# A change to a kernel

A Trainium2 kernel in raw Bass. Each change is traced through the code before it is run; then its result is given, and at the end why.

## The inputs

From the reference program:

~~~python
kernel_name = 'mk_early_fusion_embed_d1_tok_img256_r4_73974f'
~~~

The reference program's inputs, by name, type and shape:

~~~text
x: float32 [64, 64, 64, 3]
x_txt: int32 [64, 77]
L0_tok_fc0_w: float32 [3, 32]
L0_tok_fc0_b: float32 [32]
L0_tok_ln0_g: float32 [32]
L0_tok_ln0_b: float32 [32]
L0_tok_w1r: float32 [4, 32, 32, 12, 12]
L0_tok_w1i: float32 [4, 32, 32, 12, 12]
L0_tok_w2r: float32 [4, 32, 32, 12, 12]
L0_tok_w2i: float32 [4, 32, 32, 12, 12]
L0_tok_conv_w: float32 [4, 32, 32]
L0_tok_conv_b: float32 [4, 32]
L0_tok_ln_g: float32 [4, 32]
L0_tok_ln_b: float32 [4, 32]
L0_tok_fc1_w: float32 [32, 128]
L0_tok_fc1_b: float32 [128]
L0_tok_fc2_w: float32 [128, 64]
L0_tok_fc2_b: float32 [64]
L0_tok_fc3_w: float32 [64, 1]
L0_tok_fc3_b: float32 [1]
L0_txt_token_emb: float32 [8000, 64]
L0_txt_instr_emb: float32 [1024, 64]
L0_txt_arg_emb: float32 [1024, 64]
L0_txt_gamma: float32 [64]
L0_txt_beta: float32 [64]
L0_attn_W_qkv: float32 [192, 64]
L0_attn_W_proj: float32 [64, 64]
L0_attn_b_proj: float32 [64]
L0_attn_temperature: float32 [1]
L0_ffn_route_id: int32 [64]
L0_ffn_Wi: float32 [128, 64]
L0_ffn_bi: float32 [128]
L0_ffn_Wr: float32 [2, 16, 128, 128]
L0_ffn_br: float32 [2, 16, 128]
L0_ffn_Ws: float32 [2, 1, 128, 128]
L0_ffn_bs: float32 [2, 1, 128]
L0_ffn_Wo: float32 [64, 128]
L0_ffn_bo: float32 [64]
~~~

## The kernel

This version passes the check below. Parts that the changes do not touch are left out, as marked.

~~~python
import numpy as np
import concourse.bass as bass
from concourse import mybir
from contextlib import ExitStack
F32 = mybir.dt.float32
I32 = mybir.dt.int32
ALU = mybir.AluOpType
ACT = mybir.ActivationFunctionType
AX = mybir.AxisListType
IMGS, Y, X, C = 64, 64, 64, 32
PAIRS = IMGS // 2
KX, KYH = 12, 12
KY = 2 * KYH
MODES = KYH * KX
LAYERS = 4
CH = C // 2
STEM = 0
COUPLES = PAIRS // 2
TRIG = 2 * KX
EPS = 1e-5
TXT = 77
TOK = Y + TXT
# ... lines 23 to 29 stand in the diff
    eng.wait_ge(sem, value)
def waits_apart(eng, passed):
    eng.sem_inc(passed, 1)
def couple(step, i, per, pairs=2):
    for p in range(pairs):
        for j in range(per):
            step(i, p, j)
def each_step(eng, step, drain, per):
    couple(step, 0, per)
    couple(step, 1, per)
    with eng.Fori(2, COUPLES - 1) as i:
        couple(step, i, per)
    couple(step, COUPLES - 1, per)
    couple(step, COUPLES, per, drain)
def behind(i, p, j, lag, per):
    n, j = divmod(per * p + j - lag, per)
    i, p = i + n // 2, n % 2
    if isinstance(i, int) and not 0 <= i < COUPLES:
        return None
    return i, p, j
def token_network(nc, t, tokens):
    with ExitStack() as ctx:
        def sb(name, shape, dt=F32):
            return ctx.enter_context(nc.sbuf_tensor(name, shape, dt))
        def sem(name):
            return ctx.enter_context(nc.semaphore(name))
        h_dram = nc.dram_tensor("h_scratch", [PAIRS, 128, 16 * 128], F32).ap()
        g_dram = nc.dram_tensor("g_scratch", [IMGS, KY, 2, 2, 6 * CH * 2], F32).ap()
        wsb = sb("wsb", [128, MODES, 2, C])
        xsb = sb("xsb", [128, MODES, IMGS])
        hc = [sb(f"hc{p}", [128, 16, 128]) for p in range(2)]
        ho = [sb(f"ho{h}", [128, 8, 128]) for h in range(2)]
        hp = [sb(f"hp{p}", [128, 2, C, 2, 16]) for p in range(2)]
# ... lines 63 to 68 left out
        var = [sb(f"var{u}", [128, 16]) for u in range(2)]
        rstd = [sb(f"rstd{u}", [128, 16]) for u in range(2)]
# ... lines 71 to 81 stand in the diff
        gbx = sb("gbx", [128, LAYERS, 2, C])
        dyi = sb("dyi", [128, 2, 32])
# ... lines 84 to 88 left out
        cb = sb("cb", [64, LAYERS, C])
# ... lines 90 to 93 left out
        stem_gb = sb("stem_gb", [128, 4])
# ... lines 95 to 104 left out
        tstat = sb("tstat", [128, TH])
        tmhalf = sb("tmhalf", [128, TH])
        PAD = 64
        add = [a1[:, b, 0:PAD + TXT] for b in range(2)]
# ... lines 109 to 115 left out
        ps = ctx.enter_context(nc.psum_tensor("ps", [128, 8, 512], F32))
# ... lines 117 to 129 left out
        passed = sem("passed")
# ... lines 131 to 138 left out
        main_ready = sem("main_ready")
# ... lines 140 to 143 left out
        dc_ready = sem("dc_ready")
        rstd_ready = sem("rstd_ready")
        norm_ready = sem("norm_ready")
# ... lines 147 to 150 left out
        hc_ready = sem("hc_ready")
        a_psr = sem("a_psr")
        a_ready = sem("a_ready")
        x_psr = sem("x_psr")
        x_ready = sem("x_ready")
        z_psr = sem("z_psr")
        zb_ready = [sem(f"zb_ready{c}") for c in range(2)]
        zl_psr = sem("zl_psr")
        zl_ready = sem("zl_ready")
        h_out = [sem(f"h_out{h}") for h in range(2)]
        h_in = [[sem(f"h_in{p}{h}") for h in range(2)] for p in range(2)]
        gt_in = [sem(f"gt_in{p}") for p in range(2)]
        mix_ready = sem("mix_ready")
        gs_part = sem("gs_part")
        gs_ready = sem("gs_ready")
        g_out = [sem(f"g_out{n}") for n in range(ROWBUFS)]
# ... lines 167 to 178 left out
        tnorm = sem("tnorm")
        trstd_ready = sem("trstd_ready")
# ... lines 181 to 187 left out
        TNORM = 16
        NCONST = 16 * len(loads)
        NLATE = 16 * len(late_loads)
        def rank(s, g):
            return s * PAIRS + g
# ... lines 193 to 201 stand in the diff
            return tile[0:64 + 2 * TRIG].rearrange("k e (v c r) -> k c (e v) r", v=2, r=8)[:, c:c + n]
        def hp_unit(b, h, u):
            return hp[b][:, u, :, :, 8 * h:8 * h + 8].rearrange("p c v r -> p (c v) r")
        @block.sync
        def _(sp):
# ... lines 207 to 220 left out
            def load_w(s, i):
                if not (isinstance(i, int) and i == 0 and isinstance(s, int) and s == 0):
                    sp.wait_ge(w_cent, s * COUPLES + i)
                    waits_apart(sp, passed)
                sp.dma_start(wsb[:, bass.ds(i * WCH, WCH)], t["w"][bass.ds(s, 1), :, bass.ds(i * WCH, WCH)]
                             .rearrange("a p m s c -> (a p) m s c")).then_inc(w_in, 16)
            def h_half(g, h):
                return h_dram[bass.ds(g, 1), :, 1024 * h:1024 * h + 1024].rearrange("a p n -> (a p) n")
            def store_h(s, g, h):
# ... lines 230 to 236 stand in the diff
                for c in range(2):
# ... lines 238 to 243 stand in the diff
                    if p == 0 and h == 0:
                        load_w(0, i)
                    if h == 1 and (nxt := behind(i, p, 0, -4, 2)):
                        sp.wait_ge(main_ready, 2 * rank(0, g) + 2)
                        waits_apart(sp, passed)
# ... lines 249 to 303 stand in the diff
                            waits_apart(sp, passed)
# ... lines 305 to 311 stand in the diff
                        waits_apart(sp, passed)
                        for m in range(2):
                            for k in range(2):
                                for u in range(2):
                                    row = 32 * (2 * k + u)
# ... lines 317 to 321 left out
                    if isinstance(i, int) and i == COUPLES - 1 and p == 0 and h == 0:
                        sp.wait_ge(tnorm, TNORM)
# ... lines 324 to 331 stand in the diff
                sp.wait_ge(tok_out[p], 128 * COUPLES)
        @block.tensor
        def _(pe):
# ... lines 335 to 346 left out
            def widen(s, b, g, h):
# ... lines 348 to 359 left out
            def conv(s, b, g, h):
# ... lines 361 to 368 left out
                for r in range(8):
                    for u in range(2):
                        for m in range(2):
                            k = slice(64 * u, 64 * u + 64)
                            last = nc.tensor.matmul(main_ps(s, h, u)[64 * m:64 * m + 64, r:512:8],
                                                    hc[b][k, 8 * h + r, 64 * m:64 * m + 64], cwl[k],
                                                    start=False, stop=True, skip_group_check=True,
                                                    tile_position=(64 * u, 64 * m))
                last.then_inc(main_ready, 1)
            def modes(z, b, k, col):
                for c in range(2):
                    for u in range(2):
                        rows = slice(64 * c, 64 * c + 64)
                        last = nc.tensor.matmul(z[c][64 * u:64 * u + 2 * TRIG, 32 * col:32 * col + 32],
                                                gt[b][rows, :, :, :, k].rearrange("k m x s -> k (m x s)"), dyi[rows, u, :],
                                                start=True, stop=True, tile_position=(64 * c, 64 * u))
                return last
# ... lines 386 to 392 stand in the diff
                if end == 16:
                    last.then_inc(z_psr, 1)
            def i1_last(b, g, h, e):
                if h == 0 and e == 0:
                    pe.wait_ge(gt_ready, rank(LAYERS, g) - PAIRS + 1)
                if isinstance(g, int):
                    at_least(pe, zl_ready, 8 * g + 4 * h + 2 * e)
                waits_apart(pe, passed)
# ... lines 401 to 403 left out
            def turn(s, b, g, h, k):
# ... lines 405 to 422 left out
            def f1(s, b, g, j):
# ... lines 424 to 428 left out
                for k in range(8):
                    for a in range(2):
                        for u in range(2):
                            row = 64 * a + 32 * u
# ... lines 433 to 437 left out
            def f2(s, b, g, m):
# ... lines 439 to 449 left out
            def stem():
                def step(i, p, h):
# ... lines 452 to 458 left out
                    if old:
                        f1(STEM, old[1], 2 * old[0] + old[1], 2 * old[2] + 1)
                    if c := behind(i, p, h, 5, 2):
# ... lines 462 to 520 stand in the diff
                at_least(pe, a2_ready, n)
                pe.wait_ge(zl_ready, batches_before(g, h, k))
# ... lines 523 to 539 left out
            def fc3_rows(g, h):
                pe.wait_ge(a2_ready, 4 * g + 2 * h + 2)
                at_least(pe, hst_ready, 2 * g + h)
                for k in range(2):
                    for u in range(2):
                        row = 32 * (2 * k + u)
# ... lines 546 to 548 left out
            def loaded_last(b, g):
                return 8 * (g - b) + 16 + 16 * (LAYERS - 1) * PAIRS * (1 - b)
            def last_pass(s):
# ... lines 552 to 557 stand in the diff
                        if k == 0 and (d := where(i, p, h, 3)):
                            fc3_rows(*d)
                        if k == 1 and behind(i, p, h, 0, 2):
# ... lines 561 to 566 left out
                        if c:
                            turn_last(*c, k)
# ... lines 569 to 580 stand in the diff
            pe.wait_ge(zl_ready, 8)
            last_pass(LAYERS)
        @block.scalar
        def _(act):
            act.wait_ge(const_in, NCONST)
            act.wait_ge(consts_ready, CONSTS)
            def square(s, g, h, u):
                q = 2 * rank(s, g) + h
                act.wait_ge(main_ready, q + 1)
# ... lines 590 to 596 left out
            def gelu(s, g, h, u):
                if u == 0 and h == 0:
                    act.wait_ge(a_psr, 4 * rank(s, g))
                if u == 0 and h == 1:
                    act.wait_ge(t_ready, 4 * rank(s, g))
                act.wait_ge(zt_ready, 4 * (rank(s, g) - PAIRS) + 2 * h + u + 1)
                nc.scalar.activation(hp_unit(0, h, u), zt[h][:, u].rearrange("p (n r) -> p n r", r=8), ACT.Gelu
                                     ).then_inc(hp_ready, 1)
            def hc_copy(s, g, h, k):
                if k == 0:
                    at_least(act, h_out[h], 16 * rank(s, g))
                act.wait_ge(t_ready, 4 * rank(s, g) + 2 * h + k + 1)
                dst = ho[h][:, 4 * k:4 * k + 4].rearrange("p a n -> p (a n)")
                if s is STEM:
                    nc.scalar.activation(dst, t_mid, ACT.Identity, bias=stem_gb[:, 1:2], scale=stem_gb[:, 0:1]).then_inc(hc_ready, 1)
                else:
                    nc.scalar.copy(dst, t_mid).then_inc(hc_ready, 1)
            def stem_root(g, h):
                act.wait_ge(var_ready, 4 * g + 2 * h + 2)
                nc.scalar.activation(root[h][:], sums[h][:], ACT.Sqrt).then_inc(root_ready, 1)
            def affine(g, h, k):
# ... lines 618 to 624 stand in the diff
            def z_copy(s, g):
                act.wait_ge(z_psr, rank(s, g) - PAIRS + 1)
                nc.scalar.copy(z_part(zb[0], CH, CH), z_mid[1][0:64 + 2 * TRIG].rearrange("k (c e n) -> k c e n", c=CH, e=2)
                               ).then_inc(zb_ready[1], 1)
            def x_copy(s, g):
                act.wait_ge(x_psr, rank(s, g) + 1)
                dst, src = xsb[:, :, bass.ds(2 * g, 2)], x_ps.rearrange("p (m k) -> p k m", m=2)
                if s is STEM:
                    nc.scalar.activation(dst, src, ACT.Copy, scale=stem_gb[:, 2:3]).then_inc(x_ready, 1)
                else:
                    nc.scalar.copy(dst, src).then_inc(x_ready, 1)
            def gt_part1(s, g, c):
                if c == 0:
                    act.wait_ge(gt_in[0], 32 * (rank(s, g) - PAIRS + 1))
                src, dst = gt[0][64 * c:64 * c + KY], gt[0][64 * c + 32:64 * c + 32 + KY]
                nc.scalar.copy(dst[:, :, :, 0, :], src[:, :, :, 1, :])
                last = nc.scalar.mul(dst[:, :, :, 1, :], src[:, :, :, 0, :], -1.0)
                if c == 1:
                    last.then_inc(gt_ready, 1)
            def stem():
                def step(i, p, h):
                    g, t, old = 2 * i + p, where(i, p, h, 2), behind(i, p, h, 3, 2)
                    if behind(i, p, h, 0, 2):
# ... lines 648 to 704 stand in the diff
            def gelu1(g, h, k):
# ... lines 706 to 709 left out
            def gelu2(g, h, k):
                act.wait_ge(f2_psr, 4 * g + 2 * h + k + 1)
                at_least(act, f3_psr, 2 * g + h)
                nc.scalar.activation(a2[k][:], f2_ps, ACT.Gelu, bias=fc2b[:]).then_inc(a2_ready, 1)
            def last_pass(s):
# ... lines 715 to 726 left out
                each_step(act, step, 2, 2)
# ... lines 728 to 739 stand in the diff
            last_pass(LAYERS)
        @block.vector
        def _(dve):
            def text_rows():
                n = 0
                def link(*ins):
# ... lines 746 to 760 left out
                link(v.tensor_tensor(args, pos, top[b][:, PAD:], ALU.subtract))
                for half in range(2):
# ... lines 763 to 782 stand in the diff
            def text_end(n):
                v, wide = nc.vector, [128, TH, 64]
                if n == 0:
                    dve.wait_ge(trstd_ready, 1)
                    v.tensor_tensor(emb[:], emb[:], tstat[:].unsqueeze(2).to_broadcast(wide), ALU.mult).then_inc(tnorm, 1)
                if n == 1:
                    dve.wait_ge(tnorm, TNORM - 2)
                    v.tensor_tensor(emb[:], emb[:], txt_gb[:, 0:1, :].to_broadcast(wide), ALU.mult).then_inc(tnorm, 1)
                if n == 2:
                    dve.wait_ge(tnorm, TNORM - 1)
                    v.tensor_tensor(emb[:], emb[:], txt_gb[:, 1:2, :].to_broadcast(wide), ALU.add).then_inc(tnorm, 1)
# ... lines 794 to 866 left out
            def gain(s, g, h, u):
                z = zt[h][:, u].rearrange("p (c n) -> p c n", c=C)
                dve.wait_ge(norm_ready, 4 * rank(s, g) + 2 * h + u + 1)
                nc.vector.tensor_tensor(z, z, channels(s, 0).unsqueeze(2).to_broadcast([128, C, 16]), ALU.mult
                                        ).then_inc(gain_ready, 1)
            def bias(s, g, h, u):
                z = zt[h][:, u].rearrange("p (c n) -> p c n", c=C)
                dve.wait_ge(gain_ready, 4 * rank(s, g) + 2 * h + u + 1)
                nc.vector.tensor_tensor(z, z, channels(s, 1).unsqueeze(2).to_broadcast([128, C, 16]), ALU.add
                                        ).then_inc(zt_ready, 1)
            def z_copy(s, g):
                dve.wait_ge(z_psr, rank(s, g) - PAIRS + 1)
                nc.vector.tensor_copy(z_part(zb[0], 0, CH), z_mid[0][0:64 + 2 * TRIG].rearrange("k (c e n) -> k c e n", c=CH, e=2)
                                      ).then_inc(zb_ready[0], 1)
# ... lines 881 to 886 left out
            def gt_part1(b, g):
                dve.wait_ge(gt_in[b], 16 * (g - b) + 32 + 32 * (LAYERS - 1) * PAIRS * (1 - b))
                for c in range(2):
                    src, dst = gt[b][64 * c:64 * c + KY], gt[b][64 * c + 32:64 * c + 32 + KY]
                    nc.vector.tensor_copy(dst[:, :, :, 0, :], src[:, :, :, 1, :])
                    last = nc.vector.tensor_scalar(dst[:, :, :, 1, :], src[:, :, :, 0, :], -1.0, None, ALU.mult)
                last.then_inc(gt_ready, 1)
            def w_sum(s, i):
                dve.wait_ge(w_in, 16 * (COUPLES * s + i + 1))
                if not (isinstance(i, int) and i == 0 and s is STEM):
                    dve.wait_ge(w_cent, COUPLES * s + i)
                nc.vector.tensor_reduce(wmean[:], wsb[:, bass.ds(i * WCH, WCH)],
                                        axis=AX.X, op=ALU.add).then_inc(w_mean, 1)
            def stem():
                def step(i, p, h):
# ... lines 902 to 911 left out
                    if p == 0 and h == 1 and here:
                        w_sum(STEM, i)
                for i in range(2):
                    couple(step, i, 2)
# ... lines 916 to 961 stand in the diff
                        out_copy(*d, 1 - p if h else p)
                    if c:
                        normalise(s, *c, 1)
# ... lines 965 to 979 left out
            def out_copy(g, h, b):
                dve.wait_ge(f3_psr, 2 * g + h + 1)
# ... lines 982 to 1011 stand in the diff
                    z_copy_last(0, 0, h, e)
            gt_part1(1, 1)
            last_pass(LAYERS)
        @block.gpsimd
        def _(pool):
# ... lines 1017 to 1020 left out
            def rstds(s, g, h, u):
                pool.wait_ge(var_ready, 4 * rank(s, g) + 2 * h + u + 1)
                nc.gpsimd.tensor_tensor(rstd[u][:], var[u][:], mhalf[:], ALU.pow).then_inc(rstd_ready, 1)
            def w_centre(s, i):
                k = COUPLES * s + i
                chunk = wsb[:, bass.ds(i * WCH, WCH)]
# ... lines 1027 to 1029 left out
                waits_apart(pool, passed)
# ... lines 1031 to 1033 left out
                                        ALU.subtract).then_inc(w_sub, 1)
                pool.wait_ge(w_sub, 2 * k + 2)
# ... lines 1036 to 1049 stand in the diff
                    if i == 1:
# ... lines 1051 to 1058 stand in the diff
                                                       if at.start <= c < at.stop][0]
                    nc.gpsimd.indirect_dma_start(
                        out=dst, out_offset=None, in_=t[("token_emb", "instr_emb", "arg_emb")[k]],
# ... lines 1062 to 1070 stand in the diff
HEADS, HD = 8, 8
HID, EXPERTS = 128, 16
QPAD = 160
assert 3 * BLK == TOK and KEY0[2] + KEYS == TOK
def attention_and_experts(nc, t, tokens, out):
    with ExitStack() as ctx:
        def sb(name, shape, dt=F32):
            return ctx.enter_context(nc.sbuf_tensor(name, shape, dt))
        def sem(name):
            return ctx.enter_context(nc.semaphore(name))
# ... lines 1081 to 1127 left out
        ps = ctx.enter_context(nc.psum_tensor("pst", [128, 8, 512], F32))
# ... lines 1129 to 1622 left out
    out["stem_gb"] = np.stack([np.tile(np.repeat(sg, 2), 2), np.tile(np.repeat(sb_, 2), 2), np.tile(np.repeat(sg, 2), 2),
                               np.concatenate([np.stack([sb_, zero[0:C]], axis=1).reshape(64), zero])], axis=1)
# ... lines 1625 to 1696 left out
~~~

## The check

Each version is built for the chip and then run in the instruction-level simulator with its race detector on. The run must end, and the outputs must be finite and agree with the reference within bounds. A version can fail by a data race, a semaphore race, a deadlock, NaN or inf, wrong values, a read of memory that it has not written, or a refusal by the build. The simulator fills memory that was never written with NaN and refuses most reads of bytes that still belong to an earlier tile.

## Change 1, to the kernel above

~~~diff
--- before.py
+++ after.py
@@ -23,7 +23,7 @@
 TH = (TXT + 1) // 2
 GATHERS = 8
 WCH = MODES // COUPLES
-ROWBUFS = 4
+ROWBUFS = 6
 def at_least(eng, sem, value):
     if isinstance(value, int) and value <= 0:
         return
@@ -71,11 +71,11 @@
         mhalf = sb("mhalf", [128, 16])
         sums, root, inv, step = ([sb(f"{n}{h}", [128, 2, 16]) for h in range(2)] for n in ("sums", "root", "inv", "step"))
         wmean = sb("wmean", [128, WCH, 2])
-        gs = [sb(f"gs{n}", [2 * IMGS, 2, KX // 2, 2, CH]) for n in range(ROWBUFS)]
+        gs = [sb(f"gs{n}", [128, 2, KX // 2, 2, CH]) for n in range(ROWBUFS)]
         xin = [sb(f"xin{p}", [128, 2, 128]) for p in range(2)]
         a1 = sb("a1", [128, 4, 512])
         a2 = [sb(f"a2{k}", [128, 2, 512]) for k in range(2)]
-        hst = [wsb[:, 16 * p:16 * p + 16].rearrange("p m s c -> p (m s c)") for p in range(2)]
+        hst = [hp[p][:].rearrange("p u c v r -> p (u c v r)")[:, 0:1024] for p in range(2)]
         ident = sb("ident", [128, 128])
         d1 = sb("d1", [128, 2, 2 * KX, 2])
         cy = sb("cy", [128, KY])
@@ -193,9 +193,59 @@
         def where(i, p, h, lag):
             c = behind(i, p, h, lag, 2)
             return c and (2 * c[0] + c[1], c[2])
-        def stored(eng, s, r):
-            if r >= ROWBUFS:
-                eng.wait_ge(g_out[r % ROWBUFS], 32 * (KY // ROWBUFS * (s - 1) + r // ROWBUFS))
+        def mix_number(s, half):
+            return 2 * (s - 1) + half
+        def stored(eng, s, half, e):
+            uses = 2 * mix_number(s, half) + e // ROWBUFS
+            at_least(eng, g_out[e % ROWBUFS], 64 * uses)
+        def stored_all(eng, s, half):
+            for n in range(ROWBUFS):
+                eng.wait_ge(g_out[n], 128 * (mix_number(s, half) + 1))
+                waits_apart(eng, passed)
+        def mix_banks(s, half):
+            if isinstance(s, int) and half == 0 and s == 1:
+                return 5, 4, 7
+            if isinstance(s, int) and half == 1 and s == LAYERS:
+                return 2, 3, 4, 5
+            return 4, 5, 6, 7
+        def with_mix(eng, step, drain, mix):
+            couple(step, 0, 2)
+            couple(step, 1, 2)
+            with eng.Fori(2, COUPLES - 1) as i:
+                couple(step, i, 2)
+            couple(step, COUPLES - 1, 2)
+            mix()
+            couple(step, COUPLES, 2, drain)
+        def near(s, g, n):
+            if isinstance(g, int) and not 0 <= g + n < PAIRS:
+                if isinstance(s, int) and (g + n < 0 and s == 1 or g + n >= PAIRS and s == LAYERS - 1):
+                    return None
+                return (s - 1, g + n + PAIRS) if g + n < 0 else (s + 1, g + n - PAIRS)
+            return s, g + n
+        def layer_stream(eng, step, mix):
+            def body(s):
+                with eng.Fori(2, 8) as g:
+                    step(s, g)
+                mix(s, 1)
+                with eng.Fori(8, 14) as g:
+                    step(s, g, g - 8)
+                step(s, 14, 6)
+                with eng.Fori(15, 24) as g:
+                    step(s, g, g - 8)
+                mix(s + 1, 0)
+                with eng.Fori(24, 30) as g:
+                    step(s, g)
+                step(s, 30)
+                step(s, 31)
+            step(1, 0)
+            step(1, 1)
+            with eng.Fori(1, LAYERS - 1) as s:
+                body(s)
+                step(s + 1, 0)
+                step(s + 1, 1)
+            body(LAYERS - 1)
+            step(LAYERS - 1, 32)
+            step(LAYERS - 1, 33)
         def z_part(tile, c, n):
             return tile[0:64 + 2 * TRIG].rearrange("k e (c n) -> k c e n", n=16)[:, c:c + n]
         def z_part_last(tile, c, n):
@@ -230,7 +280,9 @@
                 sp.wait_ge(hc_ready, 4 * rank(s, g) + 2 * h + 2)
                 waits_apart(sp, passed)
                 sp.dma_start(h_half(g, h), ho[h][:].rearrange("p a n -> p (a n)")).then_inc(h_out[h], 16)
-            def load_h(b, g, h):
+            def load_h(b, s, g, h):
+                sp.wait_ge(h_out[h], 16 * (rank(s, g) - PAIRS + 1))
+                waits_apart(sp, passed)
                 sp.dma_start(hc[b][:, 8 * h:8 * h + 8, :].rearrange("p a n -> p (a n)"), h_half(g, h)
                              ).then_inc(h_in[b][h], 16)
             def load_gt(b, g):
@@ -238,6 +290,16 @@
                     sp.dma_start(gt[b][64 * c:64 * c + KY].rearrange("k m x s c -> k m (x s c)"),
                                  g_dram[bass.ds(2 * g, 2), :, c].rearrange("m k b n -> k m (b n)")
                                  ).then_inc(gt_in[b], 16)
+            def mix(s, half):
+                for e in range(KY // 2):
+                    sp.wait_ge(gs_ready, KY // 2 * mix_number(s, half) + e + 1)
+                    waits_apart(sp, passed)
+                    for b in range(2):
+                        for r in range(2):
+                            row = 64 * b + 32 * r
+                            sp.dma_start(g_dram[32 * half:32 * half + 32, 2 * e + r, :, b, :],
+                                         gs[e % ROWBUFS][row:row + 32].rearrange("i g x s c -> i g (x s c)")
+                                         ).then_inc(g_out[e % ROWBUFS], 16)
             def stem_step(i, p, h):
                 g = 2 * i + p
                 if behind(i, p, h, 0, 2):
@@ -249,55 +311,35 @@
                         load_x(nxt[0], nxt[1])
                 if c := where(i, p, h, 2):
                     store_h(0, *c)
-            each_step(sp, stem_step, 1, 2)
-            def between(s, final):
+            with_mix(sp, stem_step, 1, lambda: mix(1, 0))
+            def layer_step(s, g, chunk=None):
+                here, old, older = g < PAIRS if isinstance(g, int) else True, near(s, g, -1), near(s, g, -2)
+                nxt, soon = (near(s, g, 1) or (LAYERS, 0), near(s, g, 2)) if here else (None, None)
+                if here and isinstance(s, int) and s == LAYERS - 1 and isinstance(g, int) and g == 30:
+                    soon = (LAYERS, 0)
+                if chunk is not None:
+                    load_w(s, chunk)
                 for h in range(2):
-                    sp.wait_ge(h_out[h], 16 * PAIRS * s)
-                waits_apart(sp, passed)
-                for b in range(2 if final else 1):
-                    for h in range(2):
-                        load_h(b, b, h)
-                for r in range(KY):
-                    row = (s - 1) * KY + r
-                    sp.wait_ge(gs_ready, row + 1)
-                    waits_apart(sp, passed)
-                    for b in range(2):
-                        sp.dma_start(g_dram[:, r, :, b, :],
-                                     gs[r % ROWBUFS][64 * b:64 * b + IMGS].rearrange("i g x s c -> i g (x s c)")
-                                     ).then_inc(g_out[r % ROWBUFS], 16)
-                for n in range(ROWBUFS):
-                    sp.wait_ge(g_out[n], 32 * (KY // ROWBUFS) * s)
-                    waits_apart(sp, passed)
-                load_gt(0, 0)
-                if final:
-                    load_gt(1, 1)
-                else:
-                    sp.wait_ge(z_psr, (s - 1) * PAIRS + 1)
-                    waits_apart(sp, passed)
-                    load_gt(0, 1)
-            def layer_pass(s):
-                between(s, False)
+                    if here:
+                        sp.wait_ge(main_ready, 2 * rank(s, g) + h + 1)
+                        waits_apart(sp, passed)
+                        load_h(0, *nxt, h)
+                    if h == 0 and older:
+                        store_h(*older, 1)
+                    if h == 0 and old:
+                        store_h(*old, 0)
+                    if h == 1 and soon:
+                        if isinstance(g, int) and g in (14, 30):
+                            stored_all(sp, soon[0], 0 if g == 30 else 1)
+                        sp.wait_ge(z_psr, rank(s, g) + 1 - PAIRS + 1)
+                        waits_apart(sp, passed)
+                        load_gt(0, soon[1])
+            def last_pass(s):
                 def step(i, p, h):
                     g = 2 * i + p
-                    if p == 0 and h == 0 and behind(i, p, h, 0, 2):
-                        load_w(s, i)
-                    if nxt := where(i, p, h, -2):
-                        sp.wait_ge(main_ready, 2 * rank(s, g) + h + 1)
-                        waits_apart(sp, passed)
-                        load_h(0, *nxt)
-                    if h == 1 and behind(i, p, h, 0, 2) and (nxt := where(i, p, 0, -4)):
-                        sp.wait_ge(z_psr, rank(s, g) + 1 - PAIRS + 1)
-                        waits_apart(sp, passed)
-                        load_gt(0, nxt[0])
-                    if h == 0:
-                        for lag in (3, 2):
-                            if c := where(i, p, h, lag):
-                                store_h(s, *c)
-                each_step(sp, step, 2, 2)
-            def last_pass(s):
-                between(s, True)
-                def step(i, p, h):
-                    g = 2 * i + p
+                    if isinstance(i, int) and i == 0 and p == 0 and h == 1:
+                        mix(s, 1)
+                        stored_all(sp, s, 1)
                     if behind(i, p, h, 0, 2) and (nxt := where(i, p, h, -4)):
                         if h == 0:
                             sp.wait_ge(zl_psr, 4 * g + 4)
@@ -305,7 +347,7 @@
                             load_gt(p, nxt[0])
                         sp.wait_ge(main_ready, 2 * rank(s, g) + h + 1)
                         waits_apart(sp, passed)
-                        load_h(p, *nxt)
+                        load_h(p, s, *nxt)
                     if h == 0 and (c := behind(i, p, 1, 4, 2)):
                         n = 2 * c[0] + c[1]
                         sp.wait_ge(hst_ready, 2 * n + 2)
@@ -324,8 +366,17 @@
                         sp.dma_start(tokens[:, Y:Y + TH, :], emb[0:64]).then_inc(txt_out, 16)
                         sp.dma_start(tokens[:, Y + TH:TOK, :], emb[64:128, 0:TXT - TH]).then_inc(txt_out, 16)
                 each_step(sp, step, 2, 2)
-            with sp.Fori(1, LAYERS) as s:
-                layer_pass(s)
+            for h in range(2):
+                load_h(0, 1, 0, h)
+            stored_all(sp, 1, 0)
+            load_gt(0, 0)
+            sp.wait_ge(z_psr, 1)
+            waits_apart(sp, passed)
+            load_gt(0, 1)
+            layer_stream(sp, layer_step, mix)
+            load_gt(1, 1)
+            for h in range(2):
+                load_h(1, LAYERS, 1, h)
             last_pass(LAYERS)
             sp.wait_ge(txt_out, 32)
             for p in range(2):
@@ -386,7 +437,7 @@
             def i1(s, g, first, end):
                 if first == 0:
                     pe.wait_ge(gt_ready, rank(s, g) - PAIRS + 1)
-                    pe.wait_ge(x_ready, PAIRS * s if isinstance(g, int) and g < 3 else rank(s, g) - 2)
+                    pe.wait_ge(x_ready, PAIRS if isinstance(s, int) and s == 1 and isinstance(g, int) and g == 0 else rank(s, g) - 2)
                     waits_apart(pe, passed)
                 for k in range(first, end):
                     last = modes(z_mid, 0, k, k)
@@ -462,59 +513,60 @@
                         f2(STEM, c[1], 2 * c[0] + c[1], c[2])
                     if t:
                         turn(STEM, t[1], 2 * t[0] + t[1], h, 1)
-                each_step(pe, step, 3, 2)
-            def layer(s):
-                def pair(g):
-                    return None if isinstance(g, int) and not 0 <= g < PAIRS else g
-                def step(g):
-                    here, old, older, nxt = pair(g), pair(g - 1), pair(g - 2), pair(g + 1)
-                    if here is not None:
-                        widen(s, 0, here, 0)
-                    if older is not None:
-                        turn(s, 0, older, 1, 0)
-                    if here is not None:
-                        conv(s, 0, here, 0)
-                    if older is not None:
-                        turn(s, 0, older, 1, 1)
-                        f2(s, 0, older, 0)
-                    if old is not None:
-                        turn(s, 0, old, 0, 0)
-                    if older is not None:
-                        f2(s, 0, older, 1)
-                    if old is not None:
-                        turn(s, 0, old, 0, 1)
-                    if here is not None:
-                        widen(s, 0, here, 1)
-                        conv(s, 0, here, 1)
-                    for j, piece in enumerate(((0, 6), (6, 11), (11, 16), None)):
-                        if old is not None:
-                            f1(s, 0, old, j)
-                        if nxt is not None and piece:
-                            i1(s, nxt, *piece)
-                for g in range(3):
-                    step(g)
-                with pe.Fori(3, PAIRS - 1) as g:
-                    step(g)
-                for g in range(PAIRS - 1, PAIRS + 2):
-                    step(g)
-            def mix(s):
-                pe.wait_ge(x_ready, PAIRS * s)
+                def first_mix():
+                    pe.wait_ge(hc_ready, 4 * PAIRS - 4)
+                    pe.wait_ge(a_ready, 4 * PAIRS - 6)
+                    mix(1, 0)
+                with_mix(pe, step, 3, first_mix)
+            def layer_step(s, g, chunk=None):
+                here, nxt = (near(s, g, 0), near(s, g, 1)) if not isinstance(g, int) or g < PAIRS else (None, None)
+                old, older = near(s, g, -1), near(s, g, -2)
+                def of(pair, op, *rest):
+                    if pair:
+                        op(pair[0], 0, pair[1], *rest)
+                of(here, widen, 0)
+                of(older, turn, 1, 0)
+                of(here, conv, 0)
+                of(older, turn, 1, 1)
+                of(older, f2, 0)
+                of(old, turn, 0, 0)
+                of(older, f2, 1)
+                of(old, turn, 0, 1)
+                of(here, widen, 1)
+                of(here, conv, 1)
+                for j, piece in enumerate(((0, 6), (6, 11), (11, 16), None)):
+                    of(old, f1, j)
+                    if nxt and piece:
+                        i1(*nxt, *piece)
+            def layer_mix(s, half):
+                n = rank(s, 8) if half else rank(s - 1, 24)
+                pe.wait_ge(hc_ready, 4 * n - 6)
+                pe.wait_ge(a_ready, 4 * n - 4)
+                for c in range(2):
+                    pe.wait_ge(zb_ready[c], n - PAIRS + 1)
+                pe.wait_ge(x_ready, n - 2)
+                mix(s, half)
+            def mix(s, half):
+                banks, before = mix_banks(s, half), KY // 2 * mix_number(s, half)
+                pe.wait_ge(x_ready, PAIRS * (s - 1) + PAIRS // 2 * (half + 1))
                 pe.wait_ge(w_cent, COUPLES * s)
+                pe.wait_ge(dc_ready, half + 1)
+                images = slice(IMGS // 2 * half, IMGS // 2 * half + IMGS // 2)
+                for e in range(KY // 2):
+                    if e >= len(banks):
+                        pe.wait_ge(gs_ready, before + e - len(banks) + 1)
+                    waits_apart(pe, passed)
+                    for a in range(6):
+                        for r in range(2):
+                            for b in range(2):
+                                k, row, mode = slice(64 * b, 64 * b + 64), 64 * b + 32 * r, KY * a + 2 * e + r
+                                last = nc.tensor.matmul(
+                                    ps[row:row + 32, banks[e % len(banks)], 64 * a:64 * a + 64],
+                                    xsb[k, mode, images], wsb[k, mode].rearrange("k s c -> k (s c)"),
+                                    start=True, stop=True, tile_position=(64 * b, row))
+                    last.then_inc(mix_ready, 1)
+                pe.wait_ge(gs_ready, before + KY // 2)
                 waits_apart(pe, passed)
-                for r in range(KY):
-                    row = (s - 1) * KY + r
-                    if r >= ROWBUFS:
-                        pe.wait_ge(gs_ready, row - ROWBUFS + 1)
-                        waits_apart(pe, passed)
-                    for a in range(6):
-                        for b in range(2):
-                            k = slice(64 * b, 64 * b + 64)
-                            last = nc.tensor.matmul(
-                                ps[64 * b:64 * b + IMGS, r % ROWBUFS, 64 * a:64 * a + 64],
-                                xsb[k, KY * a + r, :], wsb[k, KY * a + r].rearrange("k s c -> k (s c)"),
-                                start=True, stop=True, tile_position=(64 * b, 64 * b))
-                    last.then_inc(mix_ready, 1)
-                pe.wait_ge(gs_ready, KY * s)
             def fc1_rows(g, h, k):
                 n = 4 * g + 2 * h + k
                 pe.wait_ge(hc_ready, 4 * PAIRS * LAYERS + n + 1)
@@ -552,6 +604,11 @@
                 def step(i, p, h):
                     g = 2 * i + p
                     heads, c, nxt = where(i, p, h, 2), where(i, p, h, 1), where(i, p, h, -2)
+                    if isinstance(i, int) and i == 0 and p == 0 and h == 1:
+                        pe.wait_ge(norm_ready, 4 * PAIRS * LAYERS)
+                        pe.wait_ge(hc_ready, 4 * PAIRS * LAYERS)
+                        pe.wait_ge(zb_ready[0], (LAYERS - 1) * PAIRS)
+                        mix(s, 1)
                     for k in range(2):
                         if heads:
                             fc1_rows(*heads, k)
@@ -569,12 +626,8 @@
                 each_step(pe, step, 2, 2)
             stem()
             pe.wait_ge(late_in, NLATE)
-            pe.wait_ge(dc_ready, 1)
-            with pe.Fori(1, LAYERS) as s:
-                mix(s)
-                i1(s, 0, 0, 16)
-                layer(s)
-            mix(LAYERS)
+            i1(1, 0, 0, 16)
+            layer_stream(pe, layer_step, layer_mix)
             for h in range(2):
                 for e in range(2):
                     i1_last(0, 0, h, e)
@@ -618,7 +671,7 @@
                 act.wait_ge(t_ready, 4 * rank(LAYERS, g) + 2 * h + k + 1)
                 nc.scalar.activation(ho[h][:, 4 * k:4 * k + 4].rearrange("p a n -> p (a n)"), t_last, ACT.Identity,
                                      bias=lnp[:, 1:2], scale=lnp[:, 0:1]).then_inc(hc_ready, 1)
-            def a_copy(s, b, g, j):
+            def a_copy(s, g, j, b=0):
                 act.wait_ge(a_psr, 4 * rank(s, g) + j + 1)
                 nc.scalar.copy(asb[b][:, :, 8 * j:8 * j + 8, :].rearrange("p x g s -> p g x s"),
                                a_ps.rearrange("p (g x s) -> p g x s", g=8, s=2)).then_inc(a_ready, 1)
@@ -648,57 +701,45 @@
                         square(STEM, g, h, 0)
                         square(STEM, g, h, 1)
                     if old:
-                        a_copy(STEM, old[1], 2 * old[0] + old[1], 2 * old[2])
+                        a_copy(STEM, 2 * old[0] + old[1], 2 * old[2], old[1])
                     if t:
                         hc_copy(STEM, *t, 0)
                     if behind(i, p, h, 0, 2):
                         stem_root(g, h)
                     if old:
-                        a_copy(STEM, old[1], 2 * old[0] + old[1], 2 * old[2] + 1)
+                        a_copy(STEM, 2 * old[0] + old[1], 2 * old[2] + 1, old[1])
                     if (c := where(i, p, h, 5)) and c[1] == 1:
                         x_copy(STEM, c[0])
                     if t:
                         hc_copy(STEM, *t, 1)
                 each_step(act, step, 3, 2)
-            def layer(s):
-                def even(i, p):
-                    here, old, older, nxt = (where(i, p, 0, lag) for lag in (0, 2, 4, -2))
-                    if older:
-                        hc_copy(s, older[0], 1, 0)
-                    if here:
-                        square(s, here[0], 0, 0)
-                    if older:
-                        hc_copy(s, older[0], 1, 1)
-                    if here:
-                        square(s, here[0], 0, 1)
-                    if old:
-                        gelu(s, old[0], 1, 0)
-                        hc_copy(s, old[0], 0, 0)
-                    if here and nxt:
-                        gt_part1(s, nxt[0], 0)
-                    if old:
-                        gelu(s, old[0], 1, 1)
-                        hc_copy(s, old[0], 0, 1)
-                    if older:
-                        x_copy(s, older[0])
-                    if here and nxt:
-                        gt_part1(s, nxt[0], 1)
-                def odd(i, p):
-                    here, old, nxt = (where(i, p, 0, lag) for lag in (0, 2, -2))
-                    if here:
-                        square(s, here[0], 1, 0)
-                        square(s, here[0], 1, 1)
-                    if old:
-                        for j in range(4):
-                            if j == 3 and nxt:
-                                z_copy(s, nxt[0])
-                            a_copy(s, 0, old[0], j)
-                    elif nxt:
-                        z_copy(s, nxt[0])
-                    if here:
-                        gelu(s, here[0], 0, 0)
-                        gelu(s, here[0], 0, 1)
-                each_step(act, lambda i, p, h: odd(i, p) if h else even(i, p), 2, 2)
+            def layer_step(s, g, chunk=None):
+                here, nxt = (near(s, g, 0), near(s, g, 1)) if not isinstance(g, int) or g < PAIRS else (None, None)
+                old, older = near(s, g, -1), near(s, g, -2)
+                def of(pair, op, *rest):
+                    if pair:
+                        op(*pair, *rest)
+                of(older, hc_copy, 1, 0)
+                of(here, square, 0, 0)
+                of(older, hc_copy, 1, 1)
+                of(here, square, 0, 1)
+                of(old, gelu, 1, 0)
+                of(old, hc_copy, 0, 0)
+                of(nxt, gt_part1, 0)
+                of(old, gelu, 1, 1)
+                of(old, hc_copy, 0, 1)
+                of(older, x_copy)
+                of(nxt, gt_part1, 1)
+                of(here, square, 1, 0)
+                of(here, square, 1, 1)
+                if isinstance(g, int) and g == PAIRS - 1 and nxt:
+                    conv_weights(nxt[0])
+                for j in range(4):
+                    if j == 3:
+                        of(nxt, z_copy)
+                    of(old, a_copy, j)
+                of(here, gelu, 0, 0)
+                of(here, gelu, 0, 1)
             def conv_weights(s):
                 act.wait_ge(main_ready, 2 * PAIRS * s)
                 nc.scalar.copy(cwl[:], cw[:, bass.ds(s - 1, 1)].rearrange("p a n -> p (a n)")).then_inc(cw_ready, 1)
@@ -728,12 +769,11 @@
             stem()
             act.sem_inc(hp_ready, 4 * PAIRS)
             act.wait_ge(late_in, NLATE)
-            with act.Fori(1, LAYERS) as s:
-                conv_weights(s)
-                for c in range(2):
-                    gt_part1(s, 0, c)
-                z_copy(s, 0)
-                layer(s)
+            conv_weights(1)
+            for c in range(2):
+                gt_part1(1, 0, c)
+            z_copy(1, 0)
+            layer_stream(act, layer_step, lambda s, half: None)
             conv_weights(LAYERS)
             for h in range(2):
                 act.wait_ge(h_out[h], 16 * PAIRS * LAYERS)
@@ -763,20 +803,24 @@
                     k, r, w = TH * half, slice(64 * half, 64 * half + 64), TH if half == 0 else TXT - TH
                     for m, src in enumerate((state[r, k:k + w], add[b][r, PAD + k:PAD + k + w], args[r, k:k + w])):
                         v.tensor_copy(idx[r, m, 0:w], src).then_inc(idx_ready, 1)
-            def text_norm():
-                v, wide, n = nc.vector, [128, TH, 64], 0
+            def chained(n):
                 def link(*ins):
                     nonlocal n
                     for x in ins:
                         x.then_inc(tnorm, 1)
                     n += len(ins)
                     dve.wait_ge(tnorm, n)
+                return link
+            def text_sum():
+                v, wide, link = nc.vector, [128, TH, 64], chained(0)
                 dve.wait_ge(gathered, 16 * 3 * TH)
                 for rows in (rows1, rows2):
                     link(*[v.tensor_tensor(emb[:, piece], emb[:, piece], tile, ALU.add) for piece, tile in rows])
                 link(v.tensor_reduce(tstat[:], emb[:], axis=AX.X, op=ALU.add))
                 link(v.tensor_scalar(tstat[:], tstat[:], 1.0 / 64, None, ALU.mult))
                 link(v.tensor_tensor(emb[:], emb[:], tstat[:].unsqueeze(2).to_broadcast(wide), ALU.subtract))
+            def text_squares():
+                v, link = nc.vector, chained(TNORM - 8)
                 link(*[v.tensor_tensor(tile, emb[:, piece], emb[:, piece], ALU.mult) for piece, tile in rows1])
                 link(*[v.tensor_reduce(tstat[:, piece], tile, axis=AX.X, op=ALU.add) for piece, tile in rows1])
                 link(v.tensor_scalar(tstat[:], tstat[:], 1.0 / 64, EPS, ALU.mult, ALU.add))
@@ -916,46 +960,43 @@
                 text_rows()
                 with dve.Fori(2, COUPLES) as i:
                     couple(step, i, 2)
+                constant(0)
+                mix(1, 0)
                 couple(step, COUPLES, 2, 3)
-            def layer(s):
-                def even(i, p):
-                    here, old = where(i, p, 0, 0), where(i, p, 0, 1)
-                    if old:
-                        normalise(s, *old, 0)
-                        gain(s, *old, 0)
-                        bias(s, *old, 0)
-                        normalise(s, *old, 1)
-                        gain(s, *old, 1)
-                    if here:
-                        reduce(s, *here, 0)
-                    if old:
-                        bias(s, *old, 1)
-                    if here:
-                        reduce(s, *here, 1)
-                def odd(i, p):
-                    here, old = where(i, p, 1, 0), where(i, p, 1, 1)
-                    if old:
-                        normalise(s, *old, 0)
-                        gain(s, *old, 0)
-                        bias(s, *old, 0)
-                    if here:
-                        reduce(s, *here, 0)
-                    if old:
-                        normalise(s, *old, 1)
-                    if here:
-                        reduce(s, *here, 1)
-                    if old:
-                        gain(s, *old, 1)
-                    if nxt := where(i, p, 0, -2):
-                        z_copy(s, nxt[0])
-                    if old:
-                        bias(s, *old, 1)
-                    if here and p == 0:
-                        w_sum(s, i)
-                each_step(dve, lambda i, p, h: odd(i, p) if h else even(i, p), 2, 2)
+            def constant(half):
+                dve.wait_ge(x_ready, PAIRS // 2 * (half + 1))
+                dc = xsb[:, 0, IMGS // 2 * half:IMGS // 2 * half + IMGS // 2]
+                nc.vector.tensor_scalar(dc, dc, stem_gb[:, 3:4], None, ALU.add).then_inc(dc_ready, 1)
+            def layer_step(s, g, chunk=None):
+                here, nxt = (near(s, g, 0), near(s, g, 1)) if not isinstance(g, int) or g < PAIRS else (None, None)
+                old = near(s, g, -1)
+                def of(pair, op, *rest):
+                    if pair:
+                        op(*pair, *rest)
+                of(old, normalise, 1, 0)
+                of(old, gain, 1, 0)
+                of(old, bias, 1, 0)
+                of(old, normalise, 1, 1)
+                of(old, gain, 1, 1)
+                of(here, reduce, 0, 0)
+                of(old, bias, 1, 1)
+                of(here, reduce, 0, 1)
+                of(here, normalise, 0, 0)
+                of(here, gain, 0, 0)
+                of(here, bias, 0, 0)
+                of(here, reduce, 1, 0)
+                of(here, normalise, 0, 1)
+                of(here, reduce, 1, 1)
+                of(here, gain, 0, 1)
+                of(nxt, z_copy)
+                of(here, bias, 0, 1)
+                if chunk is not None:
+                    w_sum(s, chunk)
             def last_pass(s):
                 def step(i, p, h):
                     c, nxt = where(i, p, h, 1), where(i, p, h, -2)
+                    if isinstance(i, int) and i == 0 and p == 0 and h == 1:
+                        mix(s, 1)
                     if c:
                         normalise(s, *c, 0)
                     if d := where(i, p, h, 3):
@@ -982,30 +1023,29 @@
                 if h == 0:
                     at_least(dve, tok_out[b], 64 * (g - b))
                 nc.vector.tensor_scalar(hst[b][:, 512 * h:512 * h + 512], f3_ps, fc3b[:], None, ALU.add).then_inc(hst_ready, 1)
-            def mix(s):
-                for r in range(KY):
-                    stored(dve, s, r)
-                    dve.wait_ge(mix_ready, (s - 1) * KY + r + 1)
-                    copy = nc.vector.tensor_copy(gs[r % ROWBUFS][:].rearrange("i g a s c -> i g (a s) c"),
-                                                 ps[:, r % ROWBUFS, 0:KX * C].rearrange("i (n g c) -> i g n c", g=2, c=CH))
-                    if r == 0:
+            def mix(s, half):
+                m = mix_number(s, half)
+                for e in range(KY // 2):
+                    stored(dve, s, half, e)
+                    dve.wait_ge(mix_ready, KY // 2 * m + e + 1)
+                    bank = mix_banks(s, half)[e % len(mix_banks(s, half))]
+                    copy = nc.vector.tensor_copy(gs[e % ROWBUFS][:].rearrange("i g a s c -> i g (a s) c"),
+                                                 ps[:, bank, 0:KX * C].rearrange("i (n g c) -> i g n c", g=2, c=CH))
+                    if e == 0:
                         copy.then_inc(gs_part, 1)
-                        dve.wait_ge(gs_part, s)
-                        dc = gs[0][0:IMGS, :, 0, 0, :]
-                        copy = nc.vector.tensor_tensor(dc, dc, cb[:, bass.ds(s - 1, 1), :]
+                        dve.wait_ge(gs_part, m + 1)
+                        dc = gs[0][0:IMGS // 2, :, 0, 0, :]
+                        copy = nc.vector.tensor_tensor(dc, dc, cb[0:IMGS // 2, bass.ds(s - 1, 1), :]
                                                        .rearrange("p a (g c) -> p (a g) c", g=2), ALU.add)
                     copy.then_inc(gs_ready, 1)
             stem()
-            dve.wait_ge(x_ready, PAIRS)
-            nc.vector.tensor_scalar(xsb[:, 0, :], xsb[:, 0, :], stem_gb[:, 3:4], None, ALU.add).then_inc(dc_ready, 1)
+            text_sum()
+            constant(1)
             dve.sem_inc(gain_ready, 4 * PAIRS)
-            text_norm()
             dve.wait_ge(late_in, NLATE)
-            with dve.Fori(1, LAYERS) as s:
-                mix(s)
-                z_copy(s, 0)
-                layer(s)
-            mix(LAYERS)
+            z_copy(1, 0)
+            layer_stream(dve, layer_step, mix)
+            text_squares()
             gt_part1(0, 0)
             for h in range(2):
                 for e in range(2):
@@ -1036,14 +1076,20 @@
                 waits_apart(pool, passed)
                 nc.gpsimd.tensor_tensor(chunk[:, :, 0, :], chunk[:, :, 0, :], sgn[:].unsqueeze(2).to_broadcast([128, WCH, C]),
                                         ALU.mult).then_inc(w_cent, 1)
-            def run_pass(s, final=False):
+            def layer_step(s, g, chunk=None):
+                if isinstance(g, int) and g >= PAIRS:
+                    return
+                for h in range(2):
+                    for u in range(2):
+                        rstds(s, g, h, u)
+                if chunk is not None:
+                    w_centre(s, chunk)
+            def last_pass(s):
                 def step(i, p, h):
-                    if behind(i, p, h, 0, 2):
-                        for u in range(2):
-                            rstds(s, 2 * i + p, h, u)
-                        if p == 0 and h == 1 and not final:
-                            w_centre(s, i)
-                each_step(pool, step, 0, 2)
+                    for u in range(2):
+                        rstds(s, 2 * i + p, h, u)
+                with pool.Fori(0, COUPLES) as i:
+                    couple(step, i, 2)
             def stem():
                 for i in range(COUPLES):
                     w_centre(STEM, i)
@@ -1051,8 +1097,6 @@
                         pool.wait_ge(idx_ready, 6)
                     if i > 0:
                         gather(GATHERS * (i - 1), min(GATHERS, 3 * TH - GATHERS * (i - 1)))
-                pool.wait_ge(tnorm, TNORM - 3)
-                nc.gpsimd.tensor_tensor(tstat[:], tstat[:], tmhalf[:], ALU.pow).then_inc(trstd_ready, 1)
             def gather(first, count):
                 for k, c in [divmod(n, TH) for n in range(first, first + count)]:
                     dst = emb[:, c, :] if k == 0 else [tile[:, c - at.start, :] for at, tile in (rows1, rows2)[k - 1]
@@ -1062,9 +1106,10 @@
                         in_offset=bass.IndirectOffsetOnAxis(ap=idx[:, k, c:c + 1], axis=0)).then_inc(gathered, 16)
             stem()
             pool.sem_inc(rstd_ready, 4 * PAIRS)
-            with pool.Fori(1, LAYERS) as s:
-                run_pass(s)
-            run_pass(LAYERS, final=True)
+            layer_stream(pool, layer_step, lambda s, half: None)
+            pool.wait_ge(tnorm, TNORM - 3)
+            nc.gpsimd.tensor_tensor(tstat[:], tstat[:], tmhalf[:], ALU.pow).then_inc(trstd_ready, 1)
+            last_pass(LAYERS)
 BLK = TOK // 3
 KEYS = 119
 KEY0 = [0, 11, 22]
~~~

### Trace

1. Hunks in order.
 - `ROWBUFS` 4→6. `gs` becomes six 128-partition tiles. `hst` moves from `wsb` to `hp[p]`.
 - New helpers: `mix_number`, `stored_all`, `mix_banks`, `near`, `with_mix`, `layer_stream`; `stored` is rewritten.
 - SP: `load_h` gains an `h_out` wait. `mix` issues four DMAs per event. `between` goes.
 - PE: a changed `x_ready` wait in `i1`, a new `layer_step`, new waits in `layer_mix`, and a mix of 32 images onto 32-partition quadrants.
 - ACT: `layer_step`, with `conv_weights` at pair 31. The argument order of `a_copy` changes.
 - DVE: `text_norm` is split, `constant(half)` is new, and `mix(1, 0)` moves into the stem.
 - Pool: streamed `rstds`/`w_centre`. The `pow` on `tstat` moves behind the stream.

2. Do the `near` indices cross layers correctly? `step(1,0)`: old and older are None because s==1. `step(s+1,0)` inside the loop gives old=(s,31) and older=(s,30). At int s=3, g=31, nxt is None on PE, ACT and DVE, and (LAYERS, 0) on SP. `step(3,32)` has old 31 and older 30; `step(3,33)` has None and 31. The loop runs s=1,2 and enters layer 3's first two steps, then `body(3)` continues. Every pair is visited once.

3. Do the `gs` counts fit? There are 12 events per mix and six tiles, so two uses each, with 4×16=64 per use. m=0: e=0 needs no wait, e=6 waits `g_out[0]`≥64. m=1, e=0 waits 128. Last, m=7, e=11: 64·15=960. `stored_all` waits 128·(m+1), at most 1024. A tile's next DMA group starts only after DVE waited for the full previous group, so no in-flight pair can fill a count early. That matches the Trainium skill's DMA page on completion counts.

4. Mix operands. M=32, N=64, K=64. `row=64*b+32*r` gives quadrants 0,1 for b=0 and 2,3 for b=1. Could two row tiles hit one bank × quadrant? The PSUM page of the Trainium skill makes that a collision. b=0 and b=1 never share a quadrant, so there is none. Columns 0..383 are all written with `start=True` before the copy reads 384. Mode `KY*a+2*e+r` goes to `g_dram[..., 2*e+r, :, b, :]` from partitions 64b+32r, which agrees. The `cb` addition hits partitions 0..31, which is b=0, r=0, e=0: the same mode as before.

5. Bank reuse before a mix. Middle case `mix(s+1,0)` after step 23, with n=rank(s,24). ACT has copied hc for pairs 0..21 and half of 22: 4n-6. a_copy through 22: 4n-4. z_copy through 24: n-PAIRS+1. x_copy through 21: n-2. All four waits equal what is issued, so they are both reachable and full. Stem: after couple 15, hc reaches pair 30, 124=4·32-4. a is at index 60 (pair 30, h 0), 122=4·32-6. Both match. The bank map itself is left out, so the choices (5,4,7) and (2,3,4,5) rest on unprinted names. In the last mix, `norm_ready`≥512, `hc_ready`≥512 and `zb_ready[0]`≥96 are reached by the stream.

6. Can the engines hang around a mix? PE waits for `gs_ready`, DVE for `mix_ready` and `g_out`, and SP for `gs_ready`. All three stand at the same stream position. SP's step 7 needs `z_psr` of pair 8, from PE step 7, and hc copies that ACT makes from PE step 7. `w_cent` 16(s+1) needs chunk 15, loaded, summed and centred in step 23, before the mix on each queue. No cycle shows.

7. Are weights or x overwritten early? `load_w(s,0)` in step 8 follows SP's `mix(s,1)`, which saw all twelve `gs_ready`, so PE's reads of `wsb` are over. x_copy(s,16) comes in step 18, behind PE's mix through `x_psr`. `mix(s+1,0)` reads half 0 of layer s, complete by `x_ready` 32s+16, and x_copy(s+1,0) is later. `constant(0)` and `constant(1)` touch separate columns and raise `dc_ready` to 1 and 2; PE waits `half + 1`.

8. `g_dram` and `gt`. `mix(s,1)` rewrites images 32..63, whose last layer s-1 load was pair 31 in step 29, consumed by i1 since. `stored_all` at g=14 precedes load 16 and at g=30 precedes load (s+1,0). Final: `gt_in[0]` is 3072+32=3104, exactly the wait in `gt_part1(0,0)`.

9. `h` traffic. `load_h` waits 16·(rank-PAIRS+1), meaning store (s-1,g) landed. Could later stores meet this count? `hc_copy` waits for each earlier store before refilling `ho[h]`, so the stores are serial. `conv_weights(s+1)` waits `main_ready` 64(s+1), all convs of layer s, issued by PE step 31. This closes too.

10. `hst` in `hp`. 2·32·2·16=2048 floats, and 1024 are taken. DVE writes it only after `f3_psr`, raised on PE behind the last f1 read of `hp`. `mix(LAYERS,1)` still reads `wsb`, which `hst` no longer covers.

11. DVE norm order. reduce(0,0), reduce(0,1), normalise(0,0), reduce(1,0), normalise(0,1), reduce(1,1) is the old order. Pool's `rstds` count matches.

12. Text. `text_sum` ends at 8=5 pieces+3. `chained(TNORM - 8)` starts at 8 and ends at 8+2+2+1=13, which Pool awaits as `TNORM - 3`. Does `text_squares` clobber a tile that SP refills with `load_h(1, ...)` or `load_gt(1,1)`? The homes of `rows1` and `rows2` are left out.

13. DVE's `mix(1,0)` reads `cb` before `dve.wait_ge(late_in, NLATE)`. Formerly it came after. If `cb` sits in `late_loads`, the read races its DMA unless the waits before it already cover `late_in`. The list is left out, so nothing printed decides it. `stem_gb` is already used in the stem. The PE mix reads only `xsb` and `wsb`.

14. Space: `gs` grows by 2·1536 B=3 KiB per partition. The total cannot be formed.

15. Weighing: every printed count agrees, down to exact drain values. The riskiest new accesses are the early `cb` read, with its deciding line unprinted, and the mix banks, closed by the 4n-6, 4n-4 and n-2 waits as far as the print reaches. If it fails, an unordered access comes first. The forecast is a pass with moderate confidence.

Verdict before the run: it passes the check (chance of passing: 64 in 100).

### Result

The version failed with a data race.

~~~text
PsumBankConflict: PSUM bank conflict (core 0): Activation READ(ps) and the earlier PE WRITE(ps) both use PSUM bank 6, partitions 0-31, and nothing orders them: the earlier instruction is PE instruction #36329 and engine Activation is only synchronized with PE instructions through #36320.
Prior Instruction I-12052 :  PE Matmult out=[dt.float32@ps_set+3136:[[4096, 48], [1, 32]]] in=[dt.float32@dyi_set:[[64, 64], [1, 32]], dt.float32@gt0_set+2:[[768, 64], [16, 48]]] start_tensor_calc=True stop_tensor_calc=True tile_size=(64, 64) tile_position=(0, 0) 
Current Instruction I-16633 : ACT TensorCopy wait:S[x_psr]>=128 out=[dt.float32@xsb_set+62:[[9216, 128], [64, 144], [1, 2]]] in=[dt.float32@ps_set+3072:[[4096, 128], [1, 144], [144, 2]]]  update:S[x_ready]++1
~~~

## Trying a fix

ACT's read at `ps` offset 3072 is `x_copy(3, 31)`, since `x_psr`>=128 equals `rank(3, 31) + 1`. PE's write at 3136 is column 64 of the same bank 6, reading `gt0` at `k` 2. PE #36329 is nine past the synchronized #36320. The first group of `i1_last(0, 0, 0, 0)` is likely that writer: its ninth product is `k` 2, `c` 0, `u` 0. `f2` of pair 31 raises `x_psr` in `step(3, 33)`; `i1_last` follows at once and waits only for `gt_ready`. The removed `mix(LAYERS)` before it waited `x_ready` for 128; that wait now comes later, in `last_pass`. PE must wait for all 128 `x_ready` before the first `i1_last`. Streamed `i1` calls already wait `rank(s, g) - 2`, covering every preceding `f2`, so this boundary alone needs it.

~~~diff
--- before.py
+++ after.py
@@ -629,4 +629,5 @@
             i1(1, 0, 0, 16)
             layer_stream(pe, layer_step, layer_mix)
+            pe.wait_ge(x_ready, PAIRS * LAYERS)
             for h in range(2):
                 for e in range(2):
~~~

ACT raises `x_ready` to 128 in `step(3, 33)`, needing only PE work issued before the new wait, so no cycle arises and the bank 6 read precedes the write. No later `x_copy` raises the count, and `waits_apart` in `i1_last` still follows. The remaining risk lies behind this point: the final mix in banks 2 to 5, `text_squares` on tiles with unprinted homes, and `hst` in `hp`. A pass is likelier than not. Chance of passing: 70 in 100.

The patched version passed the check.

The pass confirms that the handover to `i1_last` lacked the `x_ready` count. The line cures the fault, adding one wait on PE; it gives up any overlap of the first `i1_last` products with the last x copy, and the change stays whole. No other printed place needs the same line. The run does not show that the ninth product was the reported writer, a reading of left-out lines, and the patched version was not run on a chip.

## Why change 1 failed

The message and the Trainium skill's PSUM page give the rule: two engines' accesses to one bank × quadrant must be ordered, whichever columns they use. The wait for 128 at the head of `mix(LAYERS)` supplied that order before the change. On that page an overlap on a chip raises an error and colliding reads mostly return wrong data. A late read could also take z values for x.

The trace in hindsight. No step visited the hand-over from `layer_stream(pe, layer_step, layer_mix)` to `i1_last(0, 0, h, e)`. Step 1 did not list the removed `mix(LAYERS)` with its waits. Step 5 checked bank reuse only ahead of the mixes, and step 15 weighed only the mix banks and the `cb` read, on the ground that "every printed count agrees".

The printed code showed the gap. The hunk deletes `mix(LAYERS)` directly above `i1_last`, whose printed waits lack `x_ready`, while `i1` has one. The last printed `x_ready` wait on PE before `i1_last`, in `i1` for pair 31 of layer 3, asks for `rank(3, 31) - 2` = 125, and three x copies are still to come. That both tiles share bank 6 is confirmed only by the message; it could be suspected from the `x_ready` wait in `i1`.

The early `cb` read of step 13 stands unchanged in the patched version, where the checker reported nothing. The counts in steps 3, 7 and 8 recount correctly.

To carry over. When a block is split or moved out from between two phases, list the waits it performed and check the first accesses that followed it against the accesses that those waits covered; in PSUM, compare them by bank and quadrant.
